# A change to a kernel

A Trainium2 kernel in raw Bass. Each change is traced through the code before it is run; then its result is given, and at the end why.

## The inputs

From the reference program:

~~~python
kernel_name = 'mk_seq_preln_d1_jaxref_r8_3473b1'
~~~

The reference program's inputs, by name, type and shape:

~~~text
L0_attn_tokens: float32 [16, 256, 128]
L0_attn_Wqg: float32 [128, 1280]
L0_attn_Wkv: float32 [128, 1280]
L0_attn_Wout: float32 [1024, 128]
L0_ffn_gate_kernel: float32 [128, 16]
L0_ffn_gate_bias: float32 [16]
L0_ffn_w_gate: float32 [16, 128, 64]
L0_ffn_w_up: float32 [16, 128, 64]
L0_ffn_w_down: float32 [16, 64, 128]
L0_ffn_sw_gate: float32 [128, 128]
L0_ffn_sw_up: float32 [128, 128]
L0_ffn_sw_down: float32 [128, 128]
~~~

## The kernel

This version passes the check below. Parts that the changes do not touch are left out, as marked.

~~~python
from contextlib import ExitStack
import concourse.bass as bass
from concourse import mybir
F32 = mybir.dt.float32
F32R = mybir.dt.float32r
I32 = mybir.dt.int32
ALU = mybir.AluOpType
ACT = mybir.ActivationFunctionType
AX = mybir.AxisListType
P = 128
EPS_LN = 1e-5
INV_EPS = 1e12
# ... lines 13 to 16 left out
def kernel_body(nc, tokens, Wqg, Wkv, Wout, gate_kernel, gate_bias,
                               w_gate, w_up, w_down, sw_gate, sw_up, sw_down, out):
    B, N, D = tokens.shape
    E, _, M = w_gate.shape
    T = N // P
    DV = 64
    H = Wout.shape[0] // DV
    DK = Wqg.shape[1] // H - DV
    NP = H // 2
    EC = E // 2
    FC = EC + 1
    NG = 4
    EG = E // NG
    TOP_K = 4
    HK = H * DK
    HV = H * DV
    SLOTS = NP
# ... lines 34 to 59 stand in the diff
        def sem(name):
            return ctx.enter_context(nc.semaphore(name))
        wqk = [sb(f"wqk_{k}", [P, 2 * HK], F32R) for k in ("hi", "lo")]
        wv = [sb(f"wv_{k}", [P, HV], F32R) for k in ("hi", "lo")]
        wg = [sb(f"wg_{k}", [P, HV], F32R) for k in ("hi", "lo")]
        weg = [sb(f"weg_{k}", [P, FC * P], F32R) for k in ("hi", "lo")]
        weu = [sb(f"weu_{k}", [P, FC * P], F32R) for k in ("hi", "lo")]
        wout = sb("wout", [P, NP, D])
        wdown = sb("wdown", [P, FC, D])
        wroute = sb("wroute", [P, E])
        bias = sb("bias", [P, E])
        ident = sb("ident", [P, P])
        ones32 = sb("ones32", [P, 2, 32])
        pick = sb("pick", [P, 3 * H])
# ... lines 74 to 76 left out
        RAW = 2 * (HK + HV) + 2 * FC * P
# ... lines 78 to 81 left out
        assert 2 * (HK + HV) <= raw_experts and 2 * NP * N - N <= raw_experts
        x_in = [sb(f"x_in{q}", [P, T, D]) for q in range(2)]
        x_res = [sb(f"x_res{q}", [P, T, D]) for q in range(2)]
        xn = sb("xn", [P, T, D])
        xh, xl = ([sb(f"{name}{q}", [P, N], F32R) for q in range(2)] for name in ("xh", "xl"))
        qk_parts = sb("qk_parts", [P, 2, 2, 2, N], F32R)
# ... lines 88 to 103 stand in the diff
        it = sb("it", [P, FC, N])
        cs = sb("cs", [P, T, 2, E])
        o_sb = sb("o_sb", [P, T, D])
        def norm_tiles(name, n):
            return {k: sb(f"{name}_{k}", [P, n]) for k in ("m", "y", "t")}
        st1, mv1 = sb("st1", [P, T, 6]), sb("mv1", [P, T, 2])
        st2, mv2 = sb("st2", [P, T, 6]), sb("mv2", [P, T, 2])
        minus_half = sb("minus_half", [P, 1])
        var1, rstd1 = sb("var1", [P, T]), sb("rstd1", [P, T])
        var2, rstd2 = sb("var2", [P, T]), sb("rstd2", [P, T])
        NS = T * H
        nt = norm_tiles("norms", NS + T * H)
# ... lines 116 to 118 left out
        ssqk = sb("ssqk", [P, T, 2 * H])
        n2, rn2 = ss[:, NS:], nt["y"][:, NS:]
        rk2, vs = sb("rk2", [P, T, H]), sb("vs", [P, T, H])
        rq2 = [sb(f"rq2_{q}", [P, T, H]) for q in range(2)]
        nn, bound = sb("nn", [P, T * H]), sb("bound", [P, T * H])
# ... lines 124 to 126 left out
        rank = sb("rank", [P, T * NG])
        EB = E + 8
        cand, repl = sb("cand", [P, T, EB]), sb("repl", [P, T, EB])
        top = sb("top", [P, T, 8])
# ... lines 131 to 137 stand in the diff
        bank = {job[1:]: ps_f[n % 4] for n, job in enumerate(ORDER) if job != SKIP}
        x_loaded, x_back = ([sem(f"{name}{q}") for q in range(2)] for name in ("x_loaded", "x_back"))
        w_loaded = [sem(f"w_loaded{k}") for k in range(3)]
        c_loaded = sem("c_loaded")
        out_stored = sem("out_stored")
        consts_pool, consts_dve = sem("consts_pool"), sem("consts_dve")
        w_hi, w_lo = sem("w_hi"), sem("w_lo")
        done = {k: sem(f"{k}_done") for k in JOBS}
        read = {k: sem(f"{k}_read") for k in JOBS}
        scores_done, values_done = sem("scores_done"), sem("values_done")
        relu_done, probs_done = sem("relu_done"), sem("probs_done")
        a2_done, aw_done = sem("a2_done"), sem("aw_done")
        ln1_ready, xh_ready, rstd1_ready, rstd2_ready = sem("ln1_ready"), sem("xh_ready"), sem("rstd1_ready"), sem("rstd2_ready")
        qk_squared = sem("qk_squared")
        qk_stored, qk_loaded = [sem(f"qk_stored{q}") for q in range(2)], [sem(f"qk_loaded{q}") for q in range(2)]
        sums_done, vs_ready, v_normed = sem("sums_done"), sem("vs_ready"), sem("v_normed")
# ... lines 154 to 159 left out
        block = ctx.enter_context(nc.Block())
        def run_flat(step):
            for s in range(FIRST_STEP, LAST_STEP + 1):
                step(s, s % 2, stages(s), s)
# ... lines 164 to 176 stand in the diff
                sp.dma_start(x_in[q][:], tokens[b].rearrange("(t p) d -> p t d", p=P)).then_inc(x_loaded[q], 16)
            load_x(0, 0)
            sp.dma_start(big[:, 0:HK + HV], Wqg).then_inc(w_loaded[0], 16)
            sp.dma_start(big[:, HK + HV:2 * (HK + HV)], Wkv).then_inc(w_loaded[0], 16)
            load_x(1, 1)
            base = raw_experts
            for w, sw in ((w_gate, sw_gate), (w_up, sw_up)):
                k = 1 if w is w_gate else 2
                sp.dma_start(big[:, base:base + E * M].rearrange("p (e m) -> p e m", m=M),
                             w.rearrange("e h m -> h e m")).then_inc(w_loaded[k], 16)
                sp.dma_start(big[:, base + E * M:base + FC * P], sw).then_inc(w_loaded[k], 16)
                base += FC * P
            sp.dma_start(wout[:], Wout.rearrange("(c p) n -> p c n", p=P)).then_inc(c_loaded, 16)
            sp.dma_start(wdown[:, 0:EC, :], w_down.rearrange("(c e) m h -> (e m) c h", e=2)).then_inc(c_loaded, 16)
            sp.dma_start(wdown[:, EC, :], sw_down).then_inc(c_loaded, 16)
            sp.dma_start(wroute[:], gate_kernel).then_inc(c_loaded, 16)
            sp.dma_start(bias[:], gate_bias.rearrange("(a e) -> a e", a=1).broadcast_to([P, E])).then_inc(c_loaded, 16)
            def store_qk(b, q):
                wait(sp, qk_loaded[q], (b - q) * (QK_LOADS // 2))
                rows = qk_rows[q].rearrange("(l p) n -> p l n", p=P)
                sp.dma_start(rows, qk_parts[:].rearrange("p l a c n -> p (l a c) n").bitcast(F32))\
                  .then_inc(qk_stored[q], 16)
            def load_qk(q):
                rows = qk_rows[q].rearrange("(l a k e d) n -> l a e d k n", l=2, a=2, e=2, d=DK)
                both = qk_rows[q].rearrange("(l m e d) n -> l e d m n", l=2, e=2, d=DK)
                for e in range(2):
                    for slot in range(4):
                        at = 64 * e + DK * slot
                        dst = qkt[q][at:at + DK, :, :, :].bitcast(F32)
                        lq, lk = slot // 2, slot % 2
                        if lq == lk:
                            sp.dma_start(dst.rearrange("p a k n -> p (a k) n"), both[lq, e]).then_inc(qk_loaded[q], 16)
                        else:
                            sp.dma_start(dst[:, 0], rows[lq, 0, e]).then_inc(qk_loaded[q], 16)
                            sp.dma_start(dst[:, 1], rows[lk, 1, e]).then_inc(qk_loaded[q], 16)
            def step(s, q, on, at):
                if "A" in on:
                    wait(sp, read["y"], 2 * (s - 1))
                    sp.dma_start(x_res[q][:], tokens[s].rearrange("(t p) d -> p t d", p=P)).then_inc(x_back[q], 16)
                if "L" in on:
                    b = s + 2
                    if b + 2 < B:
                        sp.wait_ge(ln1_ready, b + 1)
                        load_x(b + 2, q)
                    sp.wait_ge(read["qk"], 2 * b + 2)
                    store_qk(b, q)
# ... lines 223 to 231 stand in the diff
            sp.wait_ge(out_stored, 16 * B)
        @block.gpsimd
        def _(pool):
            n = [0]
# ... lines 236 to 240 left out
            built(pool.memset(ident[:], 0.0))
            built(pool.affine_select(out=ident[:], in_=ident[:], compare_op=ALU.not_equal, fill=1.0, base=0,
                                     pattern=[[-1, P]], channel_multiplier=1))
            built(pool.memset(selraw, 0.0))
            for part in range(2):
                view = selraw.rearrange("k c (e m) -> k c e m", e=2)
                built(pool.affine_select(out=view, in_=view, compare_op=ALU.not_equal, fill=1.0, base=-H * part,
                                         pattern=[[-2, NP], [-1, 2], [0, DV]], channel_multiplier=1))
            built(pool.memset(pick[:], 0.0))
            view = pick[:, 0:H].rearrange("p (a j e) -> p a j e", j=4, e=2)
            built(pool.affine_select(out=view, in_=view, compare_op=ALU.not_equal, fill=1.0, base=0,
                                     pattern=[[-2, 2], [-32, 4], [-1, 2]], channel_multiplier=1))
            view = pick[:, H:3 * H].rearrange("p (c j) -> p c j", j=8)
            built(pool.affine_select(out=view, in_=view, compare_op=ALU.not_equal, fill=1.0, base=-8,
# ... lines 255 to 262 left out
            def step(s, q, on, at):
                for k in range(SLOTS):
                    if "A" in on:
                        for h in (2 * k, 2 * k + 1):
                            wait(pool, values_done, 8 * s + (h - 4) // 2 + 1)
                            pool.wait_ge(relu_done, 16 * s + h + 1)
                            pool.tensor_tensor(p[h % 4][:], r[h % 2][:], r[h % 2][:], ALU.mult).then_inc(probs_done, 1)
                    if k == 1 and "L" in on:
                        pool.wait_ge(ch_l, 3 * (s + 3))
                        root(rstd1, var1, rstd1_ready)
                    if k == 6 and "O" in on:
                        pool.wait_ge(ch_n, 3 * s)
                        root(rstd2, var2, rstd2_ready)
                    if "P" in on:
                        b = s + 1
                        if k in (4, 5, 6, 7):
# ... lines 279 to 285 stand in the diff
            run_flat(step)
        @block.tensor
        def _(pe):
            pe.wait_ge(consts_pool, 12)
            pe.wait_ge(consts_dve, 2)
            weights = {"qk": 2, "v": 3, "g": 4, "gu": 6, "lg": 7, "y": 7, "y2": 7}
            def three(dst, stat, mov):
                pe.matmul(dst, stat[0], mov[0], start=True, stop=False)
                pe.matmul(dst, stat[0], mov[1], start=False, stop=False)
                return pe.matmul(dst, stat[1], mov[0], start=False, stop=True)
            def filler(stage, kind, j, s, q, on, at):
                b = s + OFFSET[stage]
# ... lines 298 to 304 stand in the diff
                    pe.wait_ge(ln1_ready, b + 1)
                    for t in range(T):
                        last = pe.transpose(ps[:, tok[t]], xn[:, t, :], ident[:])
                elif kind == "qk":
                    if j == 0:
                        pe.wait_ge(xh_ready, b + 1)
                        pe.wait_ge(read["xT"], b + 1)
                    for c in range(2):
                        cols = slice(j * HK + c * P, j * HK + (c + 1) * P)
                        last = three(ps[:, c * N:(c + 1) * N], (wqk[0][:, cols], wqk[1][:, cols]), (xh[xb][:], xl[xb][:]))
                elif kind == "v":
                    half = slice((j % 2) * 512, (j % 2 + 1) * 512)
                    last = three(ps[:, :], (xh[xb][:, tok[j // 2]], xl[xb][:, tok[j // 2]]), (wv[0][:, half], wv[1][:, half]))
                elif kind == "g":
                    for c in range(2):
                        cols = slice((2 * j + c) * P, (2 * j + c + 1) * P)
                        last = three(ps[:, c * N:(c + 1) * N], (wg[0][:, cols], wg[1][:, cols]), (xh[xb][:], xl[xb][:]))
                elif kind == "ones":
                    sums = []
                    if "O" in on:
                        pe.wait_ge(a2_done, 8 * (s - 1) + 8)
                        for a in range(2):
                            sums.append([(ones32[:, a, :], a2[:, 4 * a + c, :]) for c in range(4)])
                    if "P" in on:
                        pe.wait_ge(qk_squared, 2 * (s + 1) + 2)
                        sums.append([(head16[:], qk_sq[:, c // 2, c % 2, :]) for c in range(4)])
                    for i, tiles in enumerate(sums):
                        for c, (which, squared) in enumerate(tiles):
                            last = pe.matmul(ps[32 * c:32 * c + 32, 0:N], which, squared,
                                             start=(i == 0), stop=(i == len(sums) - 1))
# ... lines 335 to 341 stand in the diff
                    src = rs if kind == "rT" else cs
                    for t in range(T):
                        last = pe.transpose(ps[0:2 * H, tok[t]], src[:, t, :, :].rearrange("p a h -> p (a h)"), ident[:])
                elif kind in ("rB", "cB"):
                    ready, spread = (read["rT"], rt) if kind == "rB" else (read["cT"], ct)
                    if j == 0:
                        pe.wait_ge(ready, b + 1)
                    for c in range(2):
                        last = pe.matmul(ps[:, c * N:(c + 1) * N], sel[:, 2 * j + c, :], spread[:], start=True, stop=True)
                elif kind == "y":
                    pe.wait_ge(read["rB"], 4 * b + 4)
                    for c in range(NP):
                        last = pe.matmul(ps[:, 0:D], aw[pb][:, c, tok[j]], wout[:, c, :],
                                         start=(c == 0), stop=(c == NP - 1))
                elif kind == "x2T":
                    pe.wait_ge(ln2_ready, b + 1)
                    for t in range(T):
                        last = pe.transpose(ps[:, tok[t]], xn2[:, t, :], ident[:])
                elif kind == "lg":
                    pe.wait_ge(x2h_ready, b + 1)
                    for t in range(T):
                        last = pe.matmul(ps[:, t * E:(t + 1) * E], x2t[:, tok[t]], wroute[:], start=True, stop=True)
                elif kind == "gu":
                    if j == 0:
                        pe.wait_ge(read["x2T"], b + 1)
                    cols = slice(j * P, (j + 1) * P)
                    three(ps[:, 0:N], (weg[0][:, cols], weg[1][:, cols]), (x2h[:], x2l[:]))
                    last = three(ps[:, N:2 * N], (weu[0][:, cols], weu[1][:, cols]), (x2h[:], x2l[:]))
                else:
                    pe.wait_ge(read["cB"], 4 * b + 4)
                    for c in range(FC):
                        last = pe.matmul(ps[:, 0:D], it[:, c, tok[j]], wdown[:, c, :],
                                         start=(c == 0), stop=(c == FC - 1))
                last.then_inc(done[kind], 1)
            def wait_for_bank(n, s, at):
                m, d = n - 4, 0
                while True:
# ... lines 379 to 387 stand in the diff
            def scores(b, q, k):
                if k == 0:
                    pe.wait_ge(qk_loaded[q], (b - q) * (QK_LOADS // 2) + QK_LOADS)
                for t in range(T):
                    for e in range(2):
                        if t == 0:
                            wait(pe, relu_done, 16 * b + 2 * k + e - 1)
                        rows = slice(64 * e, 64 * e + 64)
                        last = pe.matmul(ps_s[e][:, t * N:(t + 1) * N],
                                         qkt[q][rows, 1, k, t * P:(t + 1) * P], qkt[q][rows, 0, k, :],
                                         start=True, stop=True)
                        if t == T - 1:
                            last.then_inc(scores_done, 1)
            def step(s, q, on, at):
                n = 0
                for k in range(SLOTS):
                    for stage, kind, j in FILL[k]:
                        if stage in on:
                            wait_for_bank(n, s, at)
                            filler(stage, kind, j, s, q, on, at)
                        n += 1
# ... lines 409 to 415 stand in the diff
                        if k == 0:
                            pe.wait_ge(v_normed, 4 * s + 4)
                        for t in range(T):
                            for e in range(2):
                                h = 2 * k + e
# ... lines 421 to 434 stand in the diff
            base = raw_experts
            def heads(w, c):
                return w.rearrange("p (h c) -> p h c", c=c)
            act.activation(heads(wqk[0][:, 0:HK], DK), gq[:, :, 0:DK], ACT.Copy).then_inc(w_hi, 1)
            act.activation(heads(wqk[0][:, HK:2 * HK], DK), kv[:, :, 0:DK], ACT.Copy).then_inc(w_hi, 1)
            act.activation(heads(wv[0][:], DV), kv[:, :, DK:], ACT.Copy).then_inc(w_hi, 1)
            act.activation(heads(wg[0][:], DV), gq[:, :, DK:], ACT.Copy).then_inc(w_hi, 1)
            act.wait_ge(consts_dve, 2)
            def expert_weights():
                act.wait_ge(w_loaded[1], 32)
                act.activation(weg[0][:], big[:, base:base + FC * P], ACT.Copy).then_inc(w_hi, 1)
                act.wait_ge(w_loaded[2], 32)
                act.activation(weu[0][:], big[:, base + FC * P:base + 2 * FC * P], ACT.Copy).then_inc(w_hi, 1)
            def gates(j, s, q):
                b = s + 1
                dst = wt[1 - q][:, 2 * j:2 * j + 2, :]
                act.wait_ge(read["g"], 4 * b + j + 1)
                act.activation(dst, dst, ACT.Tanh).then_inc(gate_ready, 1)
            def evacuate(stage, kind, j, s, q):
                b = s + OFFSET[stage]
                pq = 1 - q
                ps = bank[(kind, j)]
                count = b * JOBS[kind] + j + 1
                if kind == "xT":
                    wait(act, done["g"], 4 * (b - 1))
                    act.wait_ge(done[kind], count)
                    act.activation(xh[q][:], ps[:, 0:N], ACT.Copy).then_inc(xh_ready, 1)
                elif kind == "qk":
                    wait(act, qk_stored[pq], (b - pq) * 8 + 8)
                    act.wait_ge(done[kind], count)
                    whole = ps[:].rearrange("p (c n) -> p c n", n=N)
                    act.activation(qk_parts[:, 0, j, :, :], whole, ACT.Copy)
                    wait(act, done["ones"], b)
# ... lines 468 to 477 stand in the diff
                        wait(act, aw_done, 8 * (b - 1))
                    act.wait_ge(done[kind], count)
# ... lines 480 to 488 stand in the diff
                    act.wait_ge(done[kind], count)
                    act.activation(spread[0:2 * H, :], ps[0:2 * H, 0:N], ACT.Copy).then_inc(read[kind], 1)
                elif kind == "x2T":
                    wait(act, done["gu"], FC * b)
                    act.wait_ge(done[kind], count)
                    act.activation(x2t, ps[:, 0:N], ACT.Copy)
                    act.activation(x2h[:], ps[:, 0:N], ACT.Copy).then_inc(x2h_ready, 1)
                elif kind == "lg":
                    act.wait_ge(done[kind], count)
                    act.activation(th[:], ps[:, 0:T * E], ACT.Tanh, scale=0.5).then_inc(read[kind], 1)
                elif kind == "gu":
                    if j == 0:
                        wait(act, done["y2"], 2 * b)
                    act.wait_ge(done[kind], count)
                    act.activation(it[:, j, :], ps[:, 0:N], ACT.Silu).then_inc(silu_done, 1)
            def step(s, q, on, at):
                for k in range(SLOTS):
                    if "A" in on:
                        for h in (2 * k, 2 * k + 1):
                            wait(act, probs_done, 16 * s + h - 1)
                            act.wait_ge(scores_done, 16 * s + h + 1)
                            act.activation(r[h % 2][:], ps_s[h % 2][:], ACT.Relu).then_inc(relu_done, 1)
                    if ("A" in on and k > 0) or ("O" in on and k == 0):
                        pair, b = (k - 1, s) if k > 0 else (NP - 1, s - 1)
                        if pair == 0:
                            wait(act, done["ones"], s + 2)
                            if at == 0:
                                act.wait_ge(w_lo, 4)
                        act.wait_ge(values_done, 8 * b + pair + 1)
# ... lines 518 to 534 left out
        def _(dve):
            class Chain:
# ... lines 537 to 545 left out
                def end(self):
                    assert self.n == self.per, self.n
# ... lines 548 to 556 left out
            NORM_OPS, P_OPS, O_OPS, F_OPS = 11, 2, 4, 17
            def row_stats(link, x, st, mv, var):
                for t in range(T):
                    last = dve.bn_stats(st[:, t, :], x[:, t, :])
                link(last, apart=True)
                for t in range(T):
                    last = dve.bn_aggr(mv[:, t, :], st[:, t, :])
                link(last)
                link(dve.tensor_scalar(var[:], mv[:, :, 1], EPS_LN, None, ALU.add))
            def normed_rows(x, mv, rstd, dst, ready):
                for t in range(T):
                    last = dve.tensor_scalar(dst[:, t, :], x[:, t, :], mv[:, t, 0:1],
                                             rstd[:, t:t + 1], ALU.subtract, ALU.mult)
                last.then_inc(ready, 1)
# ... lines 571 to 586 left out
            for g in range(1, NG):
                last = dve.memset(lower[:, g, 0:g], 1.0)
# ... lines 589 to 598 left out
            def projection_weights():
                rest(1, [w[:, 0:HK] for w in wqk], gq[:, :, 0:DK], DK)
                rest(2, [w[:, HK:2 * HK] for w in wqk], kv[:, :, 0:DK], DK)
                rest(3, [w[:] for w in wv], kv[:, :, DK:], DV)
                rest(4, [w[:] for w in wg], gq[:, :, DK:], DV)
            def expert_weights():
                rest(5, [w[:] for w in weg], big[:, base:base + FC * P], 0)
                rest(6, [w[:] for w in weu], big[:, base + FC * P:base + 2 * FC * P], 0)
                dve.wait_ge(c_loaded, 80)
                dve.tensor_scalar(bias[:], bias[:], 0.5, None, ALU.add).then_inc(w_lo, 1)
            def low_parts(j, b):
                dve.wait_ge(qk_squared, 2 * b + j + 1)
                dve.tensor_tensor(qk_parts[:, 1, j, :, :], bank[("qk", j)][:].rearrange("p (c n) -> p c n", n=N),
                                  qk_parts[:, 0, j, :, :].bitcast(F32), ALU.subtract).then_inc(read["qk"], 1)
            def sums(j, b):
                t, half = divmod(j, 2)
                dve.wait_ge(read["v"], 4 * b + j + 1)
                dve.tensor_reduce(ssv[:, t, half * NP:(half + 1) * NP],
                                  squares_at(j).rearrange("p (h d) -> p h d", d=DV), AX.X, ALU.add)\
                   .then_inc(sums_done, 1)
            def head_sums(P_on, O_on, s):
                dve.wait_ge(done["nT"], s + 2)
                sums = bank[("nT", 0)][:, 0:T * 3 * H].rearrange("p (t h) -> p t h", t=T)
                if O_on:
                    last = dve.tensor_copy(n2.rearrange("p (t h) -> p t h", t=T), sums[:, :, 0:H])
                if P_on:
                    last = dve.tensor_scalar(ssqk[:], sums[:, :, H:3 * H], MIN_NORM2, None, ALU.max)
                last.then_inc(read["nT"], 1)
            def norms_start(link, P_on, O_on, s):
                if P_on:
                    dve.wait_ge(sums_done, 4 * s + 8)
                dve.wait_ge(read["nT"], s + 2)
# ... lines 631 to 637 left out
            def value_scales(link, b, c):
# ... lines 639 to 641 left out
                wait(dve, v_normed, 4 * b)
# ... lines 643 to 651 left out
            def route_scores(link, b):
                dve.wait_ge(read["lg"], b + 1)
                link(dve.scalar_tensor_tensor(out=sc[:].rearrange("p (t e) -> p t e", t=T),
                                              in0=th[:].rearrange("p (t e) -> p t e", t=T), scalar=0.5,
                                              in1=broadcast(bias[:], [P, T, E], 1), op0=ALU.mult, op1=ALU.add))
                s4 = sc[:].rearrange("p (g e) -> p g e", e=EG)
                dve.tensor_tensor(pairs[:, :, 0:3], s4[:, :, 0:3], s4[:, :, 1:4], ALU.add)
                dve.tensor_tensor(pairs[:, :, 3:5], s4[:, :, 0:2], s4[:, :, 2:4], ALU.add)
                link(dve.tensor_tensor(pairs[:, :, 5:6], s4[:, :, 0:1], s4[:, :, 3:4], ALU.add))
                link(dve.tensor_reduce(gsum[:], pairs[:], AX.X, ALU.max))
            def route_groups(link):
                s4 = sc[:].rearrange("p (g e) -> p g e", e=EG)
                gs = gsum[:].rearrange("p (t g) -> p t g", t=T)
                other, own = broadcast(gs, [P, T, NG, NG], 2), broadcast(gs, [P, T, NG, NG], 3)
                dve.tensor_tensor(gt[:], other, own, ALU.is_gt)
                link(dve.tensor_tensor(eq[:], other, own, ALU.is_equal))
                link(dve.tensor_tensor(eq[:], eq[:], broadcast(lower[:], [P, T, NG, NG], 1), ALU.mult))
                link(dve.tensor_tensor(gt[:], gt[:], eq[:], ALU.add))
                link(dve.tensor_reduce(rank[:].rearrange("p (t g) -> p t g", t=T), gt[:], AX.X, ALU.add))
                for t in range(T):
                    out = cand[:, t, 0:E].rearrange("p (g e) -> p g e", e=EG)
                    kept = broadcast(rank[:, t * NG:(t + 1) * NG], [P, NG, EG], 2)
                    last = dve.scalar_tensor_tensor(out=out, in0=kept, scalar=2.0, in1=s4[:, t * NG:(t + 1) * NG, :],
                                                    op0=ALU.is_lt, op1=ALU.mult)
                link(last)
            def route_experts(link, b):
                dve.memset(carrier[:], 0.0)
                for t in range(T):
                    last = dve.max(top[:, t, :], cand[:, t, :])
                link(last)
                link(dve.memset(top[:, :, TOP_K:8], SENTINEL), apart=True)
                for t in range(T):
                    last = dve.match_replace(repl[:, t, :], top[:, t, :], cand[:, t, :], 0.0)
                link(last)
                link(dve.tensor_tensor(chosen[:], cand[:, :, 0:E], repl[:, :, 0:E], ALU.subtract))
                link(dve.tensor_reduce(den[:], chosen[:], AX.X, ALU.add))
                link(dve.tensor_scalar(den[:], den[:], 1e-20, None, ALU.add))
                link(dve.reciprocal(den[:], den[:]))
                link(dve.scalar_tensor_tensor(out=comb[:], in0=chosen[:], scalar=SCALE,
                                              in1=broadcast(den[:], [P, T, E], 2), op0=ALU.mult, op1=ALU.mult))
                split(link, cs, comb[:], c_ready)
            def step(s, q, on, at):
                pq = 1 - q
                O, F = "O" in on, "F" in on
                b, fb = s - 1, s - 2
                if O:
                    link_o = Chain(ch_o, O_OPS, b)
                if F:
                    link_f = Chain(ch_f, F_OPS, fb)
                def gate_up(cs):
                    for c in cs:
                        dve.wait_ge(silu_done, FC * fb + c + 1)
                        dve.tensor_tensor(it[:, c, :], bank[("gu", c)][:, N:2 * N], it[:, c, :], ALU.mult)\
                           .then_inc(read["gu"], 1)
                def scale_heads(js):
                    for j in js:
                        dve.wait_ge(done["rB"], 4 * b + j + 1)
                        dve.wait_ge(aw_done, 8 * b + 8)
                        part = aw[pq][:, 2 * j:2 * j + 2, :]
                        dve.tensor_tensor(part, bank[("rB", j)][:].rearrange("p (c n) -> p c n", n=N), part, ALU.mult)\
                           .then_inc(read["rB"], 1)
                def scale_hidden(js):
                    for j in js:
                        dve.wait_ge(read["gu"], FC * fb + 2 * j + 2)
                        dve.wait_ge(done["cB"], 4 * fb + j + 1)
                        part = it[:, 2 * j:2 * j + 2, :]
# ... lines 718 to 727 stand in the diff
                    link_l = Chain(ch_l, 3, s + 2)
                if P_on:
                    link_p = Chain(ch_p, P_OPS, s + 1)
                if O:
                    link_n = Chain(ch_n, 3, b)
                if P_on or O:
                    link_norms = Chain(ch_norms, NORM_OPS, s + 1)
                def gated_heads(k):
                    if ("A" in on and k > 0) or (O and k == 0):
                        pair, ab, ap = (k - 1, s, q) if k > 0 else (NP - 1, b, pq)
                        dve.wait_ge(a2_done, 8 * ab + pair + 1)
                        dve.wait_ge(gate_ready, 4 * ab + pair // 2 + 1)
                        if pair == 0:
                            wait(dve, done["y"], 2 * (s - 1))
                        dve.tensor_tensor(aw[ap][:, pair, :], ps_a[pair % 2][:, 0:N], wt[ap][:, pair, :], ALU.mult)\
                           .then_inc(aw_done, 1)
                def head_norm_roots():
# ... lines 745 to 851 stand in the diff
                               .then_inc(read["x2T"], 1)
            run_flat(step)
_INS = ["L0_attn_tokens", "L0_attn_Wqg", "L0_attn_Wkv", "L0_attn_Wout", "L0_ffn_gate_kernel", "L0_ffn_gate_bias",
# ... lines 855 to 870 left out
~~~

## The check

Each version is built for the chip and then run in the instruction-level simulator with its race detector on. The run must end, and the outputs must be finite and agree with the reference within bounds. A version can fail by a data race, a semaphore race, a deadlock, NaN or inf, wrong values, a read of memory that it has not written, or a refusal by the build. The simulator fills memory that was never written with NaN and refuses most reads of bytes that still belong to an earlier tile.

## Change 1, to the kernel above

~~~diff
--- before.py
+++ after.py
@@ -34,26 +34,25 @@
     assert D == P and T == 2 and DK == 16 and 2 * M == P and 2 * DV == P and H == E == 16 and FC == 9
     SKIP = ("-", "skip", 0)
     FILL = [
-        [("P", "v", 0), ("F", "lg", 0), ("P", "v", 1), ("F", "gu", 0), ("F", "gu", 1)],
-        [("N", "ones", 0), ("P", "v", 2), ("F", "gu", 2), ("N", "nT", 0), ("P", "v", 3)],
-        [("F", "gu", 3), ("P", "g", 0), ("F", "gu", 4), ("F", "gu", 5)],
-        [("F", "gu", 6), ("P", "g", 1), ("F", "gu", 7), ("O", "rT", 0), ("F", "cT", 0)],
-        [("O", "rB", 0), ("O", "rB", 1), ("F", "gu", 8), ("F", "cB", 0), ("O", "rB", 2), ("O", "rB", 3), ("P", "g", 2)],
-        [("F", "cB", 1), ("L", "xT", 0), ("O", "y", 0), ("F", "cB", 2), ("O", "y", 1), ("F", "cB", 3)],
-        [("L", "qk", 0), ("P", "g", 3), ("F", "y2", 0), SKIP],
-        [("L", "qk", 1), ("F", "y2", 1), ("O", "x2T", 0), SKIP],
+        [("F", "lg", 0), ("D", "y2", 0), ("D", "y2", 1)],
+        [("N", "ones", 0), ("F", "gu", 0), ("P", "g", 0), ("N", "nT", 0), ("F", "gu", 1)],
+        [("F", "gu", 2), ("P", "g", 1), ("F", "gu", 3), ("F", "gu", 4)],
+        [("P", "g", 2), ("F", "gu", 5), ("F", "cT", 0), ("F", "gu", 6), ("O", "rT", 0)],
+        [("O", "rB", 0), ("O", "rB", 1), ("F", "gu", 7), ("O", "rB", 2), ("L", "xT", 0), ("O", "rB", 3), ("P", "g", 3),
+         ("F", "gu", 8)],
+        [("O", "y", 0), ("L", "v", 0), ("O", "y", 1), ("F", "cB", 0)],
+        [("L", "v", 1), ("L", "qk", 0), ("F", "cB", 1), ("L", "v", 2), SKIP],
+        [("L", "qk", 1), ("F", "cB", 2), ("L", "v", 3), ("F", "cB", 3), ("O", "x2T", 0), SKIP],
     ]
     ORDER = [job for slot in FILL for job in slot]
     assert len(FILL) == SLOTS and len(ORDER) % 4 == 0
-    OFFSET = {"L": 2, "P": 1, "N": 1, "A": 0, "O": -1, "F": -2}
+    OFFSET = {"L": 2, "P": 1, "N": 1, "A": 0, "O": -1, "F": -2, "D": -3}
     JOBS = {"xT": 1, "qk": 2, "v": 4, "g": 4, "ones": 1, "nT": 1, "rT": 1, "rB": 4, "y": 2,
             "x2T": 1, "lg": 1, "gu": FC, "cT": 1, "cB": 4, "y2": 2}
     def stages(s):
         on = {k for k, d in OFFSET.items() if k != "N" and 0 <= s + d < B}
         return on | {"N"} if on & {"P", "O"} else on
-    ALL = set(OFFSET)
-    FIRST_STEP, LOOP_FROM, LOOP_TO, LAST_STEP = -2, 4, B - 2, B + 1
-    assert all(stages(s) == ALL for s in range(LOOP_FROM - 1, LOOP_TO)) and (LOOP_TO - LOOP_FROM) % 2 == 0
+    FIRST_STEP, LAST_STEP = -2, B + 2
     with ExitStack() as ctx:
         def sb(name, shape, dt=F32):
             return ctx.enter_context(nc.sbuf_tensor(name, shape, dt))
@@ -88,16 +87,16 @@
         qk_sq = sb("qk_sq", [P, 2, 2, N])
         qkt = [sb(f"qkt{q}", [P, 2, NP, N], F32R) for q in range(2)]
         qk_rows = [nc.dram_tensor(f"qk_rows{q}", [2 * 2 * NP * 2 * DK, N], F32, kind="Internal").ap() for q in range(2)]
-        v = [sb(f"v{q}", [P, T, HV]) for q in range(2)]
+        v = [sb(f"v{m}", [P, T, HV]) for m in range(3)]
         wt = [sb(f"wt{q}", [P, NP, N]) for q in range(2)]
         r = [sb(f"r{k}", [P, 2 * N]) for k in range(2)]
         p = [sb(f"p{k}", [P, 2 * N]) for k in range(4)]
         rs = sb("rs", [P, T, 2, H])
         rt, ct = sb("rt", [P, N], F32R), sb("ct", [P, N], F32R)
-        sq = sb("sq", [P, 4 * 512])
+        sq = sb("sq", [P, 2 * 512])
         selraw = sq[:, 0:NP * P].rearrange("p (c n) -> p c n", n=P)
         x1 = [sb(f"x1_{q}", [P, T, D]) for q in range(2)]
-        n2row = [x1[q][:].rearrange("p t d -> p (t d)") for q in range(2)]
+        n2row = sb("n2row", [P, N])
         xn2 = sb("xn2", [P, T, D])
         x2t = xn2[:].rearrange("p t d -> p (t d)")
         x2h, x2l = sb("x2h", [P, N], F32R), sb("x2l", [P, N], F32R)
@@ -131,7 +130,7 @@
         chosen = sb("chosen", [P, T, E])
         den, comb = sb("den", [P, T]), sb("comb", [P, T, E])
         split_hi = sb("split_hi", [P, T, H], F32R)
-        carrier = sb("carrier", [P, 1])
+        carrier, carrier2 = sb("carrier", [P, 1]), sb("carrier2", [1, 1])
         ps_s = [ctx.enter_context(nc.psum_tensor(f"ps_s{k}", [P, 512], F32)) for k in range(2)]
         ps_a = [ctx.enter_context(nc.psum_tensor(f"ps_a{k}", [P, 512], F32)) for k in range(2)]
         ps_f = [ctx.enter_context(nc.psum_tensor(f"ps_f{k}", [P, 512], F32)) for k in range(4)]
@@ -164,13 +163,11 @@
         def wait(eng, semaphore, value):
             if not isinstance(value, int) or value > 0:
                 eng.wait_ge(semaphore, value)
-        def at_most(value, most):
-            return min(value, most) if isinstance(value, int) else value
         def broadcast(ap, shape, at):
             return ap.unsqueeze(at).broadcast_to(shape)
         QK_LOADS = 12 * 16
         def squares_at(j):
-            return sq[:, (j % 4) * 512:(j % 4 + 1) * 512]
+            return sq[:, (j % 2) * 512:(j % 2 + 1) * 512]
         @block.sync
         def _(sp):
             def load_x(b, q):
@@ -223,9 +220,9 @@
                     sp.wait_ge(qk_stored[q], (b - q) * 8 + 16)
                     wait(sp, scores_done, 16 * (b - 1))
                     load_qk(q)
-                if "F" in on:
-                    sp.wait_ge(read["y2"], (s - 1) * 2)
-                    sp.dma_start(out[s - 2].rearrange("(t p) d -> p t d", p=P), o_sb[:])\
+                if "D" in on:
+                    sp.wait_ge(read["y2"], (s - 2) * 2)
+                    sp.dma_start(out[s - 3].rearrange("(t p) d -> p t d", p=P), o_sb[:])\
                       .then_inc(out_stored, 16)
             for s in range(FIRST_STEP, LAST_STEP + 1):
                 step(s, s % 2, stages(s), s)
@@ -279,7 +276,7 @@
                             t, half = divmod(k - 4, 2)
                             pool.wait_ge(vs_ready, b + 1)
                             pool.wait_ge(read["v"], 4 * b + k - 3)
-                            view = v[1 - q][:, t, half * 512:(half + 1) * 512].rearrange("p (h d) -> p h d", d=DV)
+                            view = v[b % 3][:, t, half * 512:(half + 1) * 512].rearrange("p (h d) -> p h d", d=DV)
                             scale = vs[:, t, half * NP:(half + 1) * NP]
                             pool.tensor_tensor(view, view, broadcast(scale, [P, NP, DV], 2), ALU.mult)\
                                 .then_inc(v_normed, 1)
@@ -298,7 +295,7 @@
                 ps = bank[(kind, j)]
                 pb = 1 - q
                 xb = q if stage == "L" else pb
-                if at is not None and kind in weights:
+                if at < 3 and kind in weights:
                     pe.wait_ge(w_lo, weights[kind])
                 tok = [slice(t * P, (t + 1) * P) for t in range(T)]
                 if kind == "xT":
@@ -335,7 +332,7 @@
                 elif kind == "nT":
                     pe.wait_ge(read["ones"], b + 1)
                     for t in range(T):
-                        last = pe.matmul(ps[:, t * 3 * H:(t + 1) * 3 * H], n2row[pb][:, tok[t]], pick[:],
+                        last = pe.matmul(ps[:, t * 3 * H:(t + 1) * 3 * H], n2row[:, tok[t]], pick[:],
                                          start=True, stop=True)
                 elif kind in ("rT", "cT"):
                     pe.wait_ge(r_ready if kind == "rT" else c_ready, b + 1)
@@ -379,9 +376,9 @@
                     if m < 0:
                         m, d = m + len(ORDER), d - 1
                     stage, kind, j = ORDER[m]
-                    if stage in (ALL if at is None else stages(at + d)):
+                    if stage in stages(at + d):
                         break
-                    if at is not None and at + d < FIRST_STEP:
+                    if at + d < FIRST_STEP:
                         return
                     m -= 4
                 wait(pe, read[kind], (s + d + OFFSET[stage]) * JOBS[kind] + j + 1)
@@ -409,7 +406,7 @@
                     if k < SLOTS - 1:
                         if "A" in on:
                             scores(s, q, k + 1)
-                    elif at is None or "A" in stages(at + 1):
+                    elif "A" in stages(at + 1):
                         scores(s + 1, 1 - q, 0)
                     if "A" in on:
                         wait(pe, aw_done, 8 * s + k - 1)
@@ -421,14 +418,14 @@
                                 if t == 0:
                                     pe.wait_ge(probs_done, 16 * s + h + 1)
                                 last = pe.matmul(ps_a[k % 2][64 * e:64 * e + 64, 0:N],
-                                                 v[q][:, t, h * DV:(h + 1) * DV], p[h % 4][:, t * N:(t + 1) * N],
+                                                 v[s % 3][:, t, h * DV:(h + 1) * DV], p[h % 4][:, t * N:(t + 1) * N],
                                                  start=(t == 0), stop=(t == T - 1))
                         last.then_inc(values_done, 1)
             run_flat(step)
         @block.scalar
         def _(act):
             act.wait_ge(consts_pool, 3)
-            act.activation(it[0:1, 0, 0:1], ident[0:1, 0:1], ACT.Silu)
+            act.activation(carrier2[:], ident[0:1, 0:1], ACT.Silu)
             act.wait_ge(w_loaded[0], 32)
             gq = big[:, 0:HK + HV].rearrange("p (h c) -> p h c", h=H)
             kv = big[:, HK + HV:2 * (HK + HV)].rearrange("p (h c) -> p h c", h=H)
@@ -468,10 +465,10 @@
                     act.activation(qk_sq[:, j, :, :], whole, ACT.Square).then_inc(qk_squared, 1)
                 elif kind == "v":
                     if j == 0:
-                        wait(act, values_done, 8 * (b - 1))
+                        wait(act, values_done, 8 * (b - 2))
                     act.wait_ge(done[kind], count)
-                    act.activation(v[pq][:, j // 2, (j % 2) * 512:(j % 2 + 1) * 512], ps[:], ACT.Copy)
-                    wait(act, sums_done, 4 * b + j - 3)
+                    act.activation(v[b % 3][:, j // 2, (j % 2) * 512:(j % 2 + 1) * 512], ps[:], ACT.Copy)
+                    wait(act, sums_done, 4 * b + j - 1)
                     act.activation(squares_at(j), ps[:], ACT.Square).then_inc(read[kind], 1)
                 elif kind == "g":
                     if j == 0:
@@ -480,9 +477,8 @@
                     dst = wt[pq][:, 2 * j:2 * j + 2, :]
                     act.activation(dst, ps[:].rearrange("p (c n) -> p c n", n=N), ACT.Silu).then_inc(read[kind], 1)
                 elif kind == "ones":
-                    wait(act, read["y2"], 2 * (s - 2))
                     act.wait_ge(done[kind], count)
-                    act.activation(n2row[pq], ps[:, 0:N], ACT.Copy).then_inc(read[kind], 1)
+                    act.activation(n2row[:], ps[:, 0:N], ACT.Copy).then_inc(read[kind], 1)
                 elif kind in ("rT", "cT"):
                     spread, uses = (rt, "rB") if kind == "rT" else (ct, "cB")
                     wait(act, done[uses], 4 * b)
@@ -718,10 +714,11 @@
                         dve.tensor_tensor(part, bank[("cB", j)][:].rearrange("p (c n) -> p c n", n=N), part,
                                           ALU.mult).then_inc(read["cB"], 1)
                 def output_rows():
-                    wait(dve, out_stored, 16 * fb)
+                    db = s - 3
+                    wait(dve, out_stored, 16 * db)
                     for t in range(T):
-                        dve.wait_ge(done["y2"], 2 * fb + t + 1)
-                        dve.tensor_tensor(o_sb[:, t, :], bank[("y2", t)][:, 0:D], x1[q][:, t, :], ALU.add)\
+                        dve.wait_ge(done["y2"], 2 * db + t + 1)
+                        dve.tensor_tensor(o_sb[:, t, :], bank[("y2", t)][:, 0:D], x1[pq][:, t, :], ALU.add)\
                            .then_inc(read["y2"], 1)
                 L_on, P_on = "L" in on, "P" in on
                 if L_on:
@@ -745,107 +742,119 @@
                     norms_start(link_norms, P_on, O, s)
                     for _ in range(3):
                         newton(link_norms, nt)
+                def residual_row(t):
+                    dve.wait_ge(done["y"], 2 * b + t + 1)
+                    dve.tensor_tensor(x1[pq][:, t, :], bank[("y", t)][:, 0:D], x_res[pq][:, t, :], ALU.add)\
+                       .then_inc(read["y"], 1)
                 for k in range(SLOTS):
                     if k == 0:
                         gated_heads(k)
+                        if F:
+                            route_scores(link_f, fb)
                         if L_on:
                             dve.wait_ge(x_loaded[q], (s + 2 - q) * 8 + 16)
                             row_stats(link_l, x_in[q], st1, mv1, var1)
                             link_l.end()
-                        if P_on:
-                            sums(0, s + 1)
-                            sums(1, s + 1)
+                        if F:
+                            route_groups(link_f)
+                        if "D" in on:
+                            output_rows()
+                    if k == 1:
+                        if F:
+                            route_experts(link_f, fb)
+                            link_f.end()
+                        gated_heads(k)
                         if F:
                             gate_up([0])
-                    if k == 1:
-                        if F:
-                            gate_up([1])
-                            route_scores(link_f, fb)
-                        gated_heads(k)
-                        if P_on:
-                            sums(2, s + 1)
-                        if F:
-                            route_groups(link_f)
-                            gate_up([2])
                         if P_on or O:
                             head_sums(P_on, O, s)
-                        if P_on:
-                            sums(3, s + 1)
+                        if F:
+                            gate_up([1])
                     if k == 2:
                         if P_on or O:
                             head_norm_roots()
                         if O:
                             head_norms(link_o, b, rq2[pq])
                         if F:
-                            gate_up([3])
+                            gate_up([2])
                         gated_heads(k)
                         if F:
-                            gate_up([4, 5])
+                            gate_up([3, 4])
                     if k == 3:
                         if O:
                             head_scales(link_o, b)
                             link_o.end()
                         gated_heads(k)
                         if F:
-                            gate_up([6])
-                            route_experts(link_f, fb)
-                            link_f.end()
-                            gate_up([7])
+                            gate_up([5])
                         if P_on:
                             value_scales(link_p, s + 1, rq2[pq])
                             link_p.end()
+                        if at == FIRST_STEP:
+                            projection_weights()
+                            dve.wait_ge(w_lo, 4)
+                        if L_on:
+                            wait(dve, done["xT"], s + 2)
+                            dve.wait_ge(rstd1_ready, s + 3)
+                            normed_rows(x_in[q], mv1, rstd1, xn, ln1_ready)
+                        if F:
+                            gate_up([6])
                     if k == 4:
                         if O:
                             scale_heads([0, 1])
                         gated_heads(k)
                         if F:
-                            gate_up([8])
-                            scale_hidden([0])
+                            gate_up([7])
                         if O:
-                            scale_heads([2, 3])
-                        if L_on:
-                            wait(dve, done["xT"], s + 2)
-                            dve.wait_ge(rstd1_ready, s + 3)
-                            normed_rows(x_in[q], mv1, rstd1, xn, ln1_ready)
-                    if k == 5:
-                        if F:
-                            scale_hidden([1])
-                        gated_heads(k)
-                        if at == FIRST_STEP:
-                            projection_weights()
-                            dve.wait_ge(w_lo, 4)
-                        if at == 0:
-                            expert_weights()
-                            dve.wait_ge(w_lo, 7)
+                            scale_heads([2])
                         if L_on:
                             dve.wait_ge(xh_ready, s + 3)
                             dve.tensor_tensor(xl[q][:], bank[("xT", 0)][:, 0:N], xh[q][:].bitcast(F32), ALU.subtract)\
                                .then_inc(read["xT"], 1)
-                        if F:
-                            scale_hidden([2, 3])
-                    if k == 6:
+                        if O:
+                            scale_heads([3])
+                        if F:
+                            gate_up([8])
+                    if k == 5:
+                        gated_heads(k)
+                        if at == 0:
+                            expert_weights()
+                            dve.wait_ge(w_lo, 7)
                         if O:
                             dve.wait_ge(x_back[pq], (b - pq) * 8 + 16)
-                            for t in range(T):
-                                dve.wait_ge(done["y"], 2 * b + t + 1)
-                                dve.tensor_tensor(x1[pq][:, t, :], bank[("y", t)][:, 0:D], x_res[pq][:, t, :], ALU.add)\
-                                   .then_inc(read["y"], 1)
+                            residual_row(0)
+                        if L_on:
+                            sums(0, s + 2)
+                        if O:
+                            residual_row(1)
                             dve.wait_ge(read["y"], 2 * b + 2)
                             row_stats(link_n, x1[pq], st2, mv2, var2)
                             link_n.end()
+                        if F:
+                            scale_hidden([0])
+                    if k == 6:
                         gated_heads(k)
                         if L_on:
+                            sums(1, s + 2)
                             low_parts(0, s + 2)
+                        if F:
+                            scale_hidden([1])
                         if O:
                             wait(dve, done["lg"], b)
                             dve.wait_ge(rstd2_ready, b + 1)
                             normed_rows(x1[pq], mv2, rstd2, xn2, ln2_ready)
+                        if L_on:
+                            sums(2, s + 2)
                     if k == 7:
                         gated_heads(k)
                         if L_on:
                             low_parts(1, s + 2)
                         if F:
-                            output_rows()
+                            scale_hidden([2])
+                        if L_on:
+                            sums(3, s + 2)
+                        if F:
+                            scale_hidden([3])
                         if O:
                             dve.wait_ge(x2h_ready, b + 1)
                             dve.tensor_tensor(x2l[:], bank[("x2T", 0)][:, 0:N], x2h[:].bitcast(F32), ALU.subtract)\
~~~

### Trace

1. Hunks in order.
 - FILL/ORDER/OFFSET: new job order. `v` moves from stage P to L, `y2` from F to new stage D (offset -3). ORDER decides `ps_f[n % 4]`. LAST_STEP becomes B+2.
 - Buffers: `v` two to three, `sq` halved to 1024 columns, `n2row` its own [P, N] tile.
 - `carrier2` [1,1] added.
 - `at_most` dropped, `squares_at` modulo 2.
 - SP: output store under D, indices shifted by one.
 - Pool: `v[b % 3]`.
 - PE: `at < 3` guard, `n2row`, `wait_for_bank` and scores without the None case, `v[s % 3]`.
 - ACT: warm-up write to `carrier2`; `v` waits `values_done` 8*(b-2) and `sums_done` 4*b+j-1; `ones` loses its `read["y2"]` wait.
 - DVE: `output_rows` uses s-3 and `x1[pq]`; the slot schedule is rewritten, with `sums` on s+2.

2. Job numbers. Slot lengths 3, 5, 4, 5, 8, 4, 5, 6 add to 40, so `len(ORDER) % 4 == 0` holds. Near the L jobs: rB2 is 20, xT 21, rB3 22, g3 23, gu8 24, y0 25, v0 26, y1 27, cB0 28, v1 29, qk0 30. xT is in bank 1, v0 in bank 2.

3. Buffer `v`. ACT at step s writes `v[b % 3]` with b = s+2, which last held batch s-1. PE reads that in step s-1, ending at `values_done` 8*s. The wait is 8*(b-2) = 8*s, so the reuse is closed. Pool at step s scales batch s+1, in another slot of the three, after `read["v"]` 4*b+k-3; at k = 7 that is 4*b+4. Closed.

4. `sq`. Square j reuses the columns of square j-2. That one's sum brings `sums_done` to 4*b+(j-2)+1 = 4*b+j-1, which is the wait. For j = 0 it asks 4*b-1, the sum j = 2 of batch b-1. `selraw` needs NP*P = 8*128 = 1024 columns, exactly the new width. ACT's `consts_dve` wait stands before any square; the lines that copy `selraw` are left out.

5. `n2row` with one buffer. ACT overwrites it in step s after `done["ones"]` for that step. PE issued the previous step's nT, its readers, before that matmul. The Trainium skill states that matmuls start and complete in program order, so the old reads have finished. The dropped `read["y2"]` wait guarded the sharing with `x1`, which has ended.

6. Stage D. y2 for batch s-3 stands at jobs 1 and 2 of step s. ACT's gu j = 0 for batch s-2 waits `done["y2"]` 2*(s-2), exactly the two y2 of batch s-3, before it rewrites `it`. `x1[pq]` has the parity of s-3, and `residual_row` rewrites it at k = 5, after `output_rows` at k = 0, with DVE's own `link_f` waits of `route_experts` at k = 1 between them. Store and wait counts: `read["y2"]` (s-2)*2 is complete for batch s-3. `carrier2` is written by ACT alone and nothing printed reads it.

7. `v` in stage L: who orders its operands? The PE branch is `last = three(ps[:, :], (xh[xb][:, tok[j // 2]], xl[xb][:, tok[j // 2]]), ...)`, with no wait of its own. The waits `pe.wait_ge(xh_ready, b + 1)` and `pe.wait_ge(read["xT"], b + 1)` stand only in qk at j = 0. With `v` in stage P, qk of that batch had run in the step before, so its waits came first. Now v0 is job 26 and qk0 is job 30.

8. Does another PE wait close it in a middle step, say s = 4? y0 is job 25 in bank 1, and `wait_for_bank(25, ...)` starts at job 21, xT, stage L on. It waits `read["xT"]` for (4+2)*1+0+1 = 7. DVE gives that increment after waiting for `xh_ready` and writing `xl`. PE passes y0 before v0, so both halves are ordered there by the bank wait.

9. Does that hold for the first trips? y0 is stage O, on only from s = 1. At s = -2, `stages(-2)` holds only L: P would be batch -1, A -2. y0, rB3, g3 and gu8 are skipped along with their bank waits, and the scores lines of slots 4 and 5 need "A".

10. PE at s = -2 by hand. xT at job 21 waits `ln1_ready` 1 and issues two transposes into bank 1. The next executed job is v0. Its `wait_for_bank(26, ...)` goes 22, 18, 14, 10, 6, 2: all off (nT is stage N, which needs P or O). Then 38 with d = -1: `at + d` = -3 < FIRST_STEP, return. No wait is issued.

11. The other wait before v0 is `pe.wait_ge(w_lo, 3)`. DVE at k = 3 runs `projection_weights()` and `dve.wait_ge(w_lo, 4)` before `normed_rows`, whose increment of `ln1_ready` let xT start. So `w_lo` is already at 4 and holds nothing back. `xl[0]` is written by DVE only at k = 4, after `xh_ready`, and `xh[0]` by ACT after `done["xT"]`.

12. So v0 reads `xh[0]` and `xl[0]` right after the transposes, while ACT has yet to copy bank 1 to `xh[0]` and DVE to subtract into `xl[0]`. Nothing orders the PE reads against those two writes. These are also the first writes to the tiles, so the bytes read would be unwritten NaN.

13. s = -1: L, P and N are on, O is off. g3's bank walk 19, 15, 11, 7, 3 ends at `read["ones"]`; v0's ends at nT, job 6, with `read["nT"]`. Neither follows xT of this step, so `xh[1]` and `xl[1]` meet the same hole. At s = 0 the scores and values waits concern relu, probs and v, and y0 is still off.

14. Could the run stall before that? At s = -2, DVE reaches k = 3 through row statistics and the weights; Pool's root supplies `rstd1_ready`. ACT's xT needs only `done["xT"]`, since `done["g"]` asks a negative count. Nothing printed blocks PE before v0.

15. Forecast. Buffers and counters close; the moved v0 does not. In the first step PE reads `xh` and `xl` unordered with their writers, on every schedule. The detector should name a data race; the NaN fill is the same fault's second face, as an unwritten read or a NaN.

Verdict before the run: it fails with a data race (chance of passing: 4 in 100).

### Result

The version failed with a data race.

~~~text
RaceCondition: Single-core race (core 0)
WRITE(xh0) without proper synchronization with prior op READ(xh0) which is PE instruction #4, but this WRITE is only synchronized with PE instructions through #2.
Prior Instruction I-1489 :  PE Matmult out=[dt.float32@ps_f2_set:[[512, 128], [1, 512]]] in=[dt.float32r@wv_lo_set:[[1024, 128], [1, 512]], dt.float32r@xh0_set:[[256, 128], [1, 128]]] start_tensor_calc=False stop_tensor_calc=False tile_size=(128, 128) tile_position=(0, 0) 
Current Instruction I-6949 : ACT Activation wait:S[xT_done]>=1 out=[dt.float32r@xh0_set:[[256, 128], [1, 256]]] in=[dt.float32@ps_f1_set:[[512, 128], [1, 256]], 0, 1, 0] func=ActivationFunctionType.Copy  update:S[xh_ready]++1
~~~

## Trying a fix

Steps 7 to 12 found this fault. PE instruction #4 is the second matmul of v0 (`xh0` with `wv_lo`, into `ps_f2`); #2 is the last transpose behind `xT_done>=1`, the wait of ACT's copy into `xh0`. The `v` branch must wait for both halves itself, in every step.

~~~diff
--- before.py
+++ after.py
@@ -311,4 +311,7 @@
                         last = three(ps[:, c * N:(c + 1) * N], (wqk[0][:, cols], wqk[1][:, cols]), (xh[xb][:], xl[xb][:]))
                 elif kind == "v":
+                    if j == 0:
+                        pe.wait_ge(xh_ready, b + 1)
+                        pe.wait_ge(read["xT"], b + 1)
                     half = slice((j % 2) * 512, (j % 2 + 1) * 512)
                     last = three(ps[:, :], (xh[xb][:, tok[j // 2]], xl[xb][:, tok[j // 2]]), (wv[0][:, half], wv[1][:, half]))
~~~

With `b = s + 2` the waits count the `xT` copies of ACT and DVE for this very batch, so v0 to v3 read finished halves. Both writers need only the transposes at job 21 and earlier work, so no cycle appears, even at s = -2. The remaining risk is a second fault in the new schedule, such as left-out lines that use `sq`, `ssv` or `big` when squares and sums now run one step earlier. Chance of passing: 85 in 100.

The patched version passed the check.

The run confirms that v0 needed its operand waits and shows no second fault in the simulator; it was not run on a chip. The patch cures the fault and keeps the new order. It gives up only v0's start ahead of the halves. "In every step" is too wide: from step 1 the bank wait for y0 already orders both. The two waits of `qk` at j = 0 now repeat waits already met, so moving them to `v` would also serve.

## Why change 1 failed

In the passing kernel `v` was a stage P job, so `qk` had waited for that batch's halves a step earlier, and the same queue carried that order on. The change took this away. The deciding rule, from the code and the message, is that a read on one engine and a write to the same bytes on another must be ordered by semaphores, by a wait of the job itself or through a chain of earlier waits. The message names the pair from the side of ACT's write, which waits only for the transposes and so is not ordered after the matmul either. A chip would be harmed: the Trainium skill says engines run unsynchronized, so v0 can read stale `xh0`.

The trace in hindsight. The forecast was right, for the right cause. Steps 7 to 12 decided it, and their job numbers, bank walk and met `w_lo` wait all recount correctly.

Step 13 is false in "the scores and values waits concern relu, probs and v": the same block also has `wait(pe, aw_done, 8 * s + k - 1)`, 3 at k = 4 in step 0. `gated_heads(3)` supplies it, before the `xl` write, so the hole there stays.

Step 4 left `selraw` open because of left-out lines; the patched version passes with the same `sq`, which settles that for the simulator, as it does the `v`, `n2row` and stage D counts. No run showed the hole at steps -1 and 0 by itself.

To carry over. When a change moves a job ahead of another that shares its operands, check which job carries the operand waits, and test the first steps, where inactive stages remove the incidental bank waits.
